# Chunked loading of x, reordered start-up matmuls, and a separate PSUM bank for each input-projection tile at the chunk boundary

A Trainium2 kernel in raw Bass, reviewed for correctness before it was run.

## The reference

~~~python
import numpy as np
import jax
import jax.numpy as jnp
def _softmax(x, axis=-1):
    return jax.nn.softmax(x, axis=axis)
def _gelu(x):
    return jax.nn.gelu(x, approximate=True)
def _silu(x):
    return jax.nn.silu(x)
def _sigmoid(x):
    return jax.nn.sigmoid(x)
def _layernorm(x, axis=-1, eps=1e-05):
    m = jnp.mean(x, axis=axis, keepdims=True)
    v = jnp.var(x, axis=axis, keepdims=True)
    return (x - m) / jnp.sqrt(v + eps)
def _scatter_add(tgt, idx, src, axis=0):
    return tgt.at[idx].add(src)
def _segment_sum(src, seg, n):
    return jax.ops.segment_sum(src, seg, n)
kernel_name = 'mk_cond_resid_d4_seqx_r4_45e015'
def setup_inputs(seed: int=0):
    np.random.seed(seed)
    _w = jnp.asarray
    def _rec_inputs():
        import jax
        import jax.numpy as jnp
        _rk = jax.random.key(seed)
        x = -0.000125 + 0.9999 * jax.random.normal(jax.random.fold_in(_rk, 1), (2, 1024, 256), jnp.float32)
        _lenS = 1024 - jax.random.randint(jax.random.fold_in(_rk, 7), (2,), 0, max(1, 1024 // 4) + 1, jnp.int32)
        _lenS2 = 1024 - jax.random.randint(jax.random.fold_in(_rk, 8), (2,), 0, max(1, 1024 // 4) + 1, jnp.int32)
        cond_1024 = 0.00782532 + 1.00527 * jax.random.normal(jax.random.fold_in(_rk, 11), (2, 256), jnp.float32)
        return (x, cond_1024)
    x, cond_1024 = _rec_inputs()
    def _L0_cond_setup():
        import jax, jax.numpy as jnp
        import numpy as np
        B, S, D = (8, 1024, 256)
        H = 16
        HD = D // H
        ACT_DIM = 256
        key = jax.random.key(seed)
        ks = jax.random.split(key, 10)
        s = 0.02
        return {'hidden_states': jax.random.normal(ks[0], (B, S, D), jnp.float32), 'activation': jax.random.normal(ks[1], (B, ACT_DIM), jnp.float32), 'W_q': jax.random.normal(ks[2], (D, D), jnp.float32) * s, 'b_q': jnp.zeros((D,), jnp.float32), 'W_kv': jax.random.normal(ks[3], (ACT_DIM, 2 * D), jnp.float32) * s, 'b_kv': jnp.zeros((2 * D,), jnp.float32), 'no_op_k': jax.random.normal(ks[4], (1, H, 1, HD), jnp.float32) * s, 'no_op_v': jax.random.normal(ks[5], (1, H, 1, HD), jnp.float32) * s, 'W_proj': jax.random.normal(ks[6], (D, D), jnp.float32) * s, 'b_proj': jnp.zeros((D,), jnp.float32)}
    _L0_cond_all = _L0_cond_setup()
    _L0_cond_in = {k: v for k, v in _L0_cond_all.items() if k in ('W_q', 'b_q', 'W_kv', 'b_kv', 'no_op_k', 'no_op_v', 'W_proj', 'b_proj')}
    del _L0_cond_all
    def _L1_cond_setup():
        import jax, jax.numpy as jnp
        import numpy as np
        TOP_K = 2
        N_EXPERTS = 8
        N_SHARED = 1
        EPS = 1e-09
        key = jax.random.key(seed)
        ks = jax.random.split(key, 10)
        B, T, d = (2, 512, 256)
        h_s, h_r, E = (512, 128, N_EXPERTS)
        return {'x': jax.random.normal(ks[0], (B, T, d), jnp.float32), 't_emb': jax.random.normal(ks[1], (B, d), jnp.float32), 'router_w': jax.random.normal(ks[2], (E, d), jnp.float32) * 0.01, 'router_t_w': jax.random.normal(ks[3], (E, d), jnp.float32) * 0.01, 'router_bias': jnp.zeros((E,), jnp.float32), 'sw1': jax.random.normal(ks[4], (h_s, d), jnp.float32) * 0.02, 'sw3': jax.random.normal(ks[5], (h_s, d), jnp.float32) * 0.02, 'sw2': jax.random.normal(ks[6], (d, h_s), jnp.float32) * 0.02, 'rw1': jax.random.normal(ks[7], (E, h_r, d), jnp.float32) * 0.02, 'rw2': jax.random.normal(ks[8], (E, d, h_r), jnp.float32) * 0.02}
    _L1_cond_all = _L1_cond_setup()
    _L1_cond_in = {k: v for k, v in _L1_cond_all.items() if k in ('router_w', 'router_t_w', 'router_bias', 'sw1', 'sw3', 'sw2', 'rw1', 'rw2')}
    del _L1_cond_all
    def _L2_cond_setup():
        import jax, jax.numpy as jnp
        import numpy as np
        B, N, D, C = (32, 64, 256, 256)
        key = jax.random.key(seed)
        k1, k2, k3, k4 = jax.random.split(key, 4)
        scale = 1.0 / np.sqrt(D)
        return {'encoded_utterance': jax.random.normal(k1, (B, D), dtype=jnp.float32), 'element_embeddings': jax.random.normal(k2, (B, N, D), dtype=jnp.float32), 'weight_matrix': jax.random.normal(k3, (2 * D, C), dtype=jnp.float32) * scale, 'W_proj': jax.random.normal(k4, (D, D), dtype=jnp.float32) * scale, 'b_proj': jnp.zeros((D,), dtype=jnp.float32)}
    _L2_cond_all = _L2_cond_setup()
    _L2_cond_in = {k: v for k, v in _L2_cond_all.items() if k in ('weight_matrix', 'W_proj', 'b_proj')}
    del _L2_cond_all
    def _L3_cond_setup():
        import jax, jax.numpy as jnp
        import numpy as np
        import math
        D = 256
        H = 256
        key = jax.random.key(seed)
        k1, k2, k3, k4 = jax.random.split(key, 4)
        x = jax.random.normal(k1, (64, 128, D), dtype=jnp.float32)
        h0 = jax.random.normal(k2, (64, H), dtype=jnp.float32)
        Wx = jax.random.normal(k3, (D, 4 * H), dtype=jnp.float32) / math.sqrt(D)
        Wh = jax.random.normal(k4, (H, 4 * H), dtype=jnp.float32) / math.sqrt(H)
        b = jnp.zeros((4 * H,), dtype=jnp.float32)
        return {'x': x, 'h0': h0, 'Wx': Wx, 'Wh': Wh, 'b': b}
    _L3_cond_all = _L3_cond_setup()
    _L3_cond_in = {k: v for k, v in _L3_cond_all.items() if k in ('Wx', 'Wh', 'b')}
    del _L3_cond_all
    return {'x': x, 'cond_1024': cond_1024, 'L0_cond_W_q': _L0_cond_in['W_q'], 'L0_cond_b_q': _L0_cond_in['b_q'], 'L0_cond_W_kv': _L0_cond_in['W_kv'], 'L0_cond_b_kv': _L0_cond_in['b_kv'], 'L0_cond_no_op_k': _L0_cond_in['no_op_k'], 'L0_cond_no_op_v': _L0_cond_in['no_op_v'], 'L0_cond_W_proj': _L0_cond_in['W_proj'], 'L0_cond_b_proj': _L0_cond_in['b_proj'], 'L1_cond_router_w': _L1_cond_in['router_w'], 'L1_cond_router_t_w': _L1_cond_in['router_t_w'], 'L1_cond_router_bias': _L1_cond_in['router_bias'], 'L1_cond_sw1': _L1_cond_in['sw1'], 'L1_cond_sw3': _L1_cond_in['sw3'], 'L1_cond_sw2': _L1_cond_in['sw2'], 'L1_cond_rw1': _L1_cond_in['rw1'], 'L1_cond_rw2': _L1_cond_in['rw2'], 'L2_cond_weight_matrix': _L2_cond_in['weight_matrix'], 'L2_cond_W_proj': _L2_cond_in['W_proj'], 'L2_cond_b_proj': _L2_cond_in['b_proj'], 'L3_cond_Wx': _L3_cond_in['Wx'], 'L3_cond_Wh': _L3_cond_in['Wh'], 'L3_cond_b': _L3_cond_in['b']}
def reference(x, cond_1024, L0_cond_W_q, L0_cond_b_q, L0_cond_W_kv, L0_cond_b_kv, L0_cond_no_op_k, L0_cond_no_op_v, L0_cond_W_proj, L0_cond_b_proj, L1_cond_router_w, L1_cond_router_t_w, L1_cond_router_bias, L1_cond_sw1, L1_cond_sw3, L1_cond_sw2, L1_cond_rw1, L1_cond_rw2, L2_cond_weight_matrix, L2_cond_W_proj, L2_cond_b_proj, L3_cond_Wx, L3_cond_Wh, L3_cond_b):
    import jax
    import jax.numpy as jnp
    def _L0_cond_ref(hidden_states, activation, W_q, b_q, W_kv, b_kv, no_op_k, no_op_v, W_proj, b_proj):
        import jax, jax.numpy as jnp
        import numpy as np
        B, S, D = (8, 1024, 256)
        H = 16
        HD = D // H
        ACT_DIM = 256
        b = hidden_states.shape[0]
        q = hidden_states @ W_q + b_q
        q = q.reshape(b, -1, H, HD).transpose(0, 2, 1, 3)
        kv = activation @ W_kv + b_kv
        k1, v1 = (kv[:, :D], kv[:, D:])
        k1 = k1.reshape(b, 1, H, HD).transpose(0, 2, 1, 3)
        v1 = v1.reshape(b, 1, H, HD).transpose(0, 2, 1, 3)
        k = jnp.concatenate([jnp.broadcast_to(no_op_k, (b, H, 1, HD)), k1], axis=2)
        v = jnp.concatenate([jnp.broadcast_to(no_op_v, (b, H, 1, HD)), v1], axis=2)
        scores = jnp.einsum('bhsd,bhkd->bhsk', q, k)
        w = jax.nn.softmax(scores, axis=-1)
        attn = jnp.einsum('bhsk,bhkd->bhsd', w, v)
        attn = attn.transpose(0, 2, 1, 3).reshape(b, -1, D)
        out = attn @ W_proj + b_proj
        return out
    def _L1_cond_ref(x, t_emb, router_w, router_t_w, router_bias, sw1, sw3, sw2, rw1, rw2):
        import jax, jax.numpy as jnp
        import numpy as np
        TOP_K = 2
        N_EXPERTS = 8
        N_SHARED = 1
        EPS = 1e-09
        B, T, C = x.shape
        N = B * T
        x_flat = x.reshape(N, C)
        shared_out = jnp.einsum('nh,dh->nd', jax.nn.silu(x_flat @ sw1.T) * (x_flat @ sw3.T), sw2)
        t_bias = t_emb @ router_t_w.T
        t_bias_flat = jnp.broadcast_to(t_bias[:, None, :], (B, T, N_EXPERTS)).reshape(N, N_EXPERTS)
        s = jax.nn.sigmoid((x_flat @ router_w.T + t_bias_flat).astype(jnp.float32))
        sel_scores = s + router_bias
        _, topk_idx = jax.lax.top_k(sel_scores, TOP_K)
        s_sel = jnp.take_along_axis(s, topk_idx, axis=1)
        denom = jnp.sum(s_sel, axis=1, keepdims=True)
        gates = jnp.where(denom > EPS, s_sel / (denom + EPS), 1.0 / TOP_K).astype(x.dtype)
        combine = jnp.sum(gates[:, :, None] * jax.nn.one_hot(topk_idx, N_EXPERTS, dtype=x.dtype), axis=1)
        H = jax.nn.gelu(jnp.einsum('nd,ehd->enh', x_flat, rw1), approximate=False)
        O = jnp.einsum('enh,edh->end', H, rw2)
        routed_out = jnp.einsum('end,ne->nd', O, combine)
        out = (shared_out + routed_out) / (N_SHARED + TOP_K)
        return out.reshape(B, T, C)
    def _L2_cond_ref(encoded_utterance, element_embeddings, weight_matrix, W_proj, b_proj):
        import jax, jax.numpy as jnp
        import numpy as np
        B, N, D, C = (32, 64, 256, 256)
        u = jax.nn.gelu(encoded_utterance @ W_proj + b_proj, approximate=False)
        W_u, W_e = (weight_matrix[:D], weight_matrix[D:])
        logits = (u @ W_u)[:, None, :] + jnp.einsum('bnd,dc->bnc', element_embeddings, W_e)
        return logits
    def _L3_cond_ref(x, h0, Wx, Wh, b):
        import jax, jax.numpy as jnp
        import numpy as np
        import math
        D = 256
        H = 256
        xz = jnp.einsum('ntd,dk->ntk', x, Wx) + b
        c0 = jnp.zeros_like(h0)
        def step(carry, xz_t):
            prev_h, prev_c = carry
            z = xz_t + prev_h @ Wh
            ai, af, ao, ag = jnp.split(z, 4, axis=1)
            i = jax.nn.sigmoid(ai)
            f = jax.nn.sigmoid(af)
            o = jax.nn.sigmoid(ao)
            g = jnp.tanh(ag)
            next_c = f * prev_c + i * g
            next_h = o * jnp.tanh(next_c)
            return ((next_h, next_c), next_h)
        _, hs = jax.lax.scan(step, (h0, c0), jnp.swapaxes(xz, 0, 1))
        return jnp.swapaxes(hs, 0, 1)
    x = x + _L0_cond_ref(x, cond_1024, L0_cond_W_q, L0_cond_b_q, L0_cond_W_kv, L0_cond_b_kv, L0_cond_no_op_k, L0_cond_no_op_v, L0_cond_W_proj, L0_cond_b_proj)
    x = x + _L1_cond_ref(x, cond_1024, L1_cond_router_w, L1_cond_router_t_w, L1_cond_router_bias, L1_cond_sw1, L1_cond_sw3, L1_cond_sw2, L1_cond_rw1, L1_cond_rw2)
    x = x + _L2_cond_ref(cond_1024, x, L2_cond_weight_matrix, L2_cond_W_proj, L2_cond_b_proj)
    x = x + _L3_cond_ref(x, cond_1024, L3_cond_Wx, L3_cond_Wh, L3_cond_b)
    return x
_drawn_inputs = setup_inputs
def setup_inputs(seed=0):
    import zlib
    import numpy as np
    out = dict(_drawn_inputs(seed))
    spreads = {'L0_cond_b_q': (0.0, 0.8),
     'L0_cond_b_kv': (0.0, 0.498),
     'L0_cond_b_proj': (0.0, 0.1),
     'L1_cond_router_bias': (0.0, 0.8),
     'L2_cond_b_proj': (0.0, 0.757),
     'L3_cond_b': (0.0, 2.0)}
    factors = {'L0_cond_W_q': 5.661,
     'L0_cond_no_op_k': 8.0,
     'L0_cond_no_op_v': 8.0,
     'L1_cond_router_w': 8.0,
     'L1_cond_router_t_w': 8.0,
     'L1_cond_sw1': 7.652,
     'L1_cond_sw3': 7.581,
     'L1_cond_sw2': 7.537,
     'L1_cond_rw1': 6.687,
     'L1_cond_rw2': 6.581,
     'L3_cond_Wh': 6.77}
    for name, (base, spread) in spreads.items():
        noise = np.random.default_rng([zlib.crc32(name.encode()), seed]).standard_normal(out[name].shape)
        drawn = base * np.exp(spread * noise) if base else spread * noise
        out[name] = jnp.asarray(drawn.astype(out[name].dtype))
    for name, factor in factors.items():
        out[name] = (out[name] * factor).astype(out[name].dtype)
    return out
~~~

## The kernel before

This version passed the check below.

Parts that the change does not touch are left out, as marked.

~~~python
from contextlib import ExitStack
import concourse.bass as bass
from concourse import mybir
F32 = mybir.dt.float32
ALU = mybir.AluOpType
ACT = mybir.ActivationFunctionType
AX = mybir.AxisListType
P = 128
B, T, D = 2, 1024, 256
C = D // P
HEADS = 16
HS = 512
MS = HS // P
E = 8
G4 = 4 * D
TOP_K = 2
EPS = 1e-9
CT = 256
CHUNKS = T // CT
NT = B * CT
Q = NT // P
HALVES = CT // P
XZ_COLS = 512
NXZ = Q * (G4 // XZ_COLS)
U_COLS = 64
Q_ORDER = tuple(range(0, Q, HALVES)) + tuple(q for q in range(Q) if q % HALVES)
LIN_BANKS = (4, 7)
U = 8
ITERS = T // U
HU = U // 2
J = 4
HC = D // J
GI, GF, GO, GC = 0, 1, 2, 3
CITERS = CT // U
STORES = 2
UPS = E + 2 * MS
UNITS = MS + E
OUTS = UNITS // 2
JOBS = UPS + C * OUTS
DOWN = 2 * UPS
SIDE_XZ = 2
assert HU == Q and C == 2 and JOBS + C + SIDE_XZ == CITERS
SMALL = {}
def _pack_small():
    at = 0
    for name, width in (("cond", C * B), ("b_q", C), ("b_kv", 2 * C), ("no_k", C), ("no_v", C),
                        ("b_proj", C), ("b_proj2", C), ("router", C * E), ("router_t", C * E),
                        ("router_bias", E), ("head", C * HEADS), ("before", E * E), ("ident", 16)):
        SMALL[name] = (at, at + width)
        at += width
    return at
N_SMALL = _pack_small()
def cond_stack_kernel(nc, x, small, wkv, wq, wproj, moe, wu, we, wproj2, wx, wh, bias_z, y):
    ctx = ExitStack()
    with ctx:
        def sb(name, shape):
            return ctx.enter_context(nc.sbuf_tensor(name, shape, F32))
        def sem(name):
            return ctx.enter_context(nc.semaphore(name))
        xz_dram = nc.dram_tensor("xz_scratch", (B, T, G4), F32).ap()
        comb_dram = nc.dram_tensor("comb_scratch", (CHUNKS, NT * E), F32).ap()
        small_sb = sb("small_sb", [P, N_SMALL])
        wkv_sb = sb("wkv_sb", [P, C, 2 * D])
        wq_sb = sb("wq_sb", [P, C, D])
        wproj_sb = sb("wproj_sb", [P, C, D])
        moe_sb = sb("moe_sb", [P, 2 * JOBS, P])
        wu_sb = sb("wu_sb", [P, C, D])
# ... lines 68 to 99 left out
        cond_out = sb("cond_out", [P, C, B])
        w1 = sb("w1", [HEADS, B, CT])
        x1 = sb("x1", [P, C, NT])
        x2 = sb("x2", [P, C, NT])
        x3 = sb("x3", [P, C, NT])
        s_in = sb("s_in", [P, Q, E])
        s_all = sb("s_all", [P, Q, E])
# ... lines 107 to 124 left out
        gate_in = sb("gate_in", [P, NT])
        hidden = sb("hidden", [P, UNITS, NT])
        xz_sb = sb("xz_sb", [P, Q, G4])
        staged = sb("staged", [P, 2, 4, D])
        blocks = sb("blocks", [P, 2, P])
        h_ring = sb("h_ring", [P, U, C, B])
        if_act = sb("if_act", [P, 2, 2, C * B, 2])
        o_act = sb("o_act", [P, 2, C * B])
        bank = [ctx.enter_context(nc.psum_tensor(f"bank{n}", [P, 512], F32)) for n in range(8)]
        t_if_b = bank[3][:, 0:3 * HC].rearrange("p (g c r) -> p g c r", g=3, r=32)
        t_c_b = bank[4][:, 0:HC].rearrange("p (c r) -> p c r", r=32)
        cell_b = bank[5][:, 0:4 * C * B].rearrange("p (v q k) -> p v q k", v=2, k=2)
        g_pairs = bank[6][:, 0:4 * C * B].rearrange("p (v q k) -> p v q k", v=2, k=2)
        c_tanh = bank[6][:, 4 * C * B:6 * C * B].rearrange("p (v q) -> p v q", v=2)
        small_in = sem("small_in")
        x_in = sem("x_in")
        w_in = {n: sem(f"{n}_in") for n in ("wkv", "wq", "wproj", "up", "down", "wu", "we", "wproj2",
                                            "wx", "wh", "bias_z")}
        kv_made = sem("kv_made")
        kv_out = sem("kv_out")
        diff_made = sem("diff_made")
        heads_made = sem("heads_made")
        u_made = sem("u_made")
        u_out = sem("u_out")
        rep_made = sem("rep_made")
        score_made = sem("score_made")
        score_out = sem("score_out")
        value_made = sem("value_made")
        value_out = sem("value_out")
        term_made = sem("term_made")
        term_out = sem("term_out")
# ... lines 156 to 212 left out
        def _(sp):
            sp.dma_start(small_sb[:, :], small).then_inc(small_in, 16)
            for name, dst, src in (("wkv", wkv_sb, wkv), ("wq", wq_sb, wq), ("wproj", wproj_sb, wproj),
                                   ("up", moe_sb[:, 0:DOWN, :], moe[:, 0:DOWN, :]),
                                   ("down", moe_sb[:, DOWN:, :], moe[:, DOWN:, :]), ("we", we_sb, we),
                                   ("wx", wx_sb, wx), ("bias_z", bias_z_sb, bias_z), ("wh", wh_sb, wh)):
                sp.dma_start(dst[:], src).then_inc(w_in[name], 16)
            def keep_gates(m):
                sp.wait_ge(comb_out, m + 1)
# ... lines 222 to 227 left out
            def gate_inputs(m):
                rows = [sp.snap(m * CT + half * P) for half in range(HALVES)]
                tiles = [sp.snap(m * NXZ + 2 * (at + 1)) for at in range(Q)]
                for at, q in enumerate(Q_ORDER):
                    b, half = q // HALVES, q % HALVES
                    sp.wait_ge(xz_out, tiles[at])
                    if half == 0:
                        for n in range(2):
                            sp.dma_start(staged[b * HU:(b + 1) * HU, n, :, :].rearrange("p g d -> p (g d)"),
                                         xz_sb[n * HU:(n + 1) * HU, q, :]).then_inc(staged_in[n], 16)
                    sp.dma_start(xz_dram[b, bass.ds(rows[half], P), :],
                                 xz_sb[:, q, :]).then_inc(xz_stored[q], 16)
            def gate_inputs_stored(m):
                stored = sp.snap(m * 16 + 32)
# ... lines 242 to 248 left out
            def bring(used, n, block_):
                sp.wait_ge(block_used[n], used)
                sp.dma_start(blocks[:, n, :], moe_sb[:, bass.ds(block_, 1), :].rearrange("p a n -> p (a n)")
                             ).then_inc(block_in[n], 16)
            def rounds(i, first, length, job=None):
                with sp.Fori(0, length) as k:
                    at = [sp.snap(i * CT + k * U + (first * U + U + n * HU)) for n in range(2)]
# ... lines 256 to 264 left out
            def store(i, piece):
# ... lines 266 to 268 left out
                sp.dma_start(y[:, :, :, bass.ds(at, per_store * U)],
                             stream[:, :, :, bass.ds(at, per_store * U)]).then_inc(y_stored, 16)
            keep_gates(0)
            sp.wait_ge(comb_stored, 32)
            spread(0)
            for m in range(1, CHUNKS):
                keep_gates(m)
            sp.wait_ge(w_in["up"], 16)
            for n in range(2):
                bring(1, n, n)
            sp.wait_ge(staged_clear, 1)
            gate_inputs(0)
            with sp.Fori(0, CHUNKS - 1) as i:
                chunk_, scaled = sp.snap(i + 1), sp.snap(i * E + E)
                gate_inputs_stored(i)
                sp.wait_ge(w_in["down"], 16)
                sp.wait_ge(comb_stored, 16 * (CHUNKS + 1))
                sp.wait_ge(expert_out, scaled)
                spread(chunk_)
# ... lines 288 to 301 left out
            for piece in range(STORES):
                rounds(CHUNKS - 1, piece * per_store, per_store - piece)
                store(CHUNKS - 1, piece)
            sp.wait_ge(y_stored, 16 * STORES * CHUNKS)
        @block.gpsimd
        def _(pool):
# ... lines 308 to 317 left out
            pool.memset(staged[:, :, :, :], 0.0).then_inc(staged_clear, 1)
            with pool.Fori(0, CHUNKS) as i:
                pool.wait_ge(x1_out, i * C + C)
                pool.tensor_copy(stream[:, :, :, bass.ds(i * CT, CT)],
                                 x1[:, :, :].rearrange("p c (b t) -> p c b t", b=B)).then_inc(x1_kept, 1)
            def keep(m):
                pool.wait_ge(x3_out, m * (C * B) + C * B)
                pool.tensor_copy(stream[:, :, :, bass.ds(m * CT, CT)],
                                 x3[:, :, :].rearrange("p c (b t) -> p c b t", b=B)).then_inc(x3_kept, 1)
            def add(m, it):
                pool.wait_ge(x3_kept, m + 2)
                pool.wait_ge(hid, it * U + U + 1)
                out = stream[:, :, :, bass.ds(it * U, U)].rearrange("p c b t -> p (c b) t")
                pool.tensor_tensor(out, out, h_ring[:, :, :, :].rearrange("p u c b -> p (c b) u"),
                                   ALU.add).then_inc(added, 1)
            keep(0)
            with pool.Fori(0, CHUNKS - 1) as i:
                with pool.Fori(0, CITERS) as k:
                    add(i, i * CITERS + k)
                keep(i + 1)
            with pool.Fori(0, CITERS) as k:
                add(CHUNKS - 1, k + (CHUNKS - 1) * CITERS)
        @block.scalar
        def _(act):
            act.dma_start(wproj2_sb[:], wproj2).then_inc(w_in["wproj2"], 16)
            act.dma_start(wu_sb[:], wu).then_inc(w_in["wu"], 16)
            act.dma_start(stream[:, :, :, :], x).then_inc(x_in, 16)
            act.wait_ge(small_in, 16)
            def weigh(i):
                act.wait_ge(d_made, i + 1)
                if i > 0:
                    act.wait_ge(attn_made, i * C)
                for b in range(B):
                    nc.scalar.activation(w1[:, b, :], bank[0][0:HEADS, b * CT:(b + 1) * CT], ACT.Sigmoid,
                                         bias=score_b[:, b:b + 1]).then_inc(w1_out, 1)
            def gate(i):
                act.wait_ge(s_in_out, i + 1)
                if i > 0:
                    act.wait_ge(comb_out, i)
                nc.scalar.activation(s_all[:, :, :].rearrange("p q e -> p (q e)"),
                                     s_in[:, :, :].rearrange("p q e -> p (q e)"), ACT.Sigmoid).then_inc(s_out, 1)
            def shared_gate(m):
                act.wait_ge(up_made, m + 1)
                if m >= 2:
                    act.wait_ge(gated_out, m - 1)
                nc.scalar.activation(sig[:, m % 2, :], bank[4 + 2 * (m % 2)][:, :],
                                     ACT.Sigmoid).then_inc(sig_out, 1)
            act.wait_ge(score_out, 2)
            weigh(0)
            gate(0)
# ... lines 368 to 375 left out
            weigh(3)
            act.wait_ge(u_made, 1)
            for m in range(C):
                nc.scalar.activation(u_act[:, m, :], bank[3][:, U_COLS + m * B:U_COLS + (m + 1) * B], ACT.Gelu,
                                     bias=b_proj2[:, m:m + 1]).then_inc(u_out, 1)
            for e in range(E):
                act.wait_ge(hid_made, e + 1)
                nc.scalar.activation(hidden[:, MS + e, :], bank[4 + e % 4][:, :], ACT.Gelu).then_inc(gelu_out, 1)
            gate(3)
            def steps(it, side=None):
                begun = [act.snap(it * U + u + 2) for u in range(U)]
                for u in range(U):
                    if side and u in side:
                        side[u]()
                    par, now = u % 2, begun[u]
                    act.wait_ge(t_if, now)
                    nc.scalar.activation(if_act[:, par, :, :, 0], t_if_b[:, 0:2, :, 0:B],
                                         ACT.Sigmoid).then_inc(a_if, 1)
                    act.wait_ge(t_c, now)
                    nc.scalar.activation(g_pairs[:, par, :, 1], t_c_b[:, :, 0:B], ACT.Tanh).then_inc(a_c, 1)
                    act.wait_ge(t_o, now)
                    nc.scalar.activation(o_act[:, par, :], t_if_b[:, 2, :, 0:B], ACT.Sigmoid).then_inc(a_o, 1)
                    act.wait_ge(cell, now)
                    nc.scalar.activation(c_tanh[:, par, :], cell_b[:, par, :, 1],
                                         ACT.Tanh).then_inc(cell_tanh, 1)
            act.preload_act_table_set("sigmoid_and_others")
            with act.Fori(0, CHUNKS - 1) as i:
                with act.Fori(0, E) as e:
                    def take_expert():
                        act.wait_ge(block_used[1], i * JOBS + e + 2)
                        nc.scalar.activation(hidden[:, bass.ds(e + MS, 1), :].rearrange("p a n -> p (a n)"),
                                             bank[7][:, :], ACT.Copy).then_inc(expert_taken, 1)
                    steps(i * CITERS + e, {U - 1: take_expert})
                act.wait_ge(expert_taken, i * E + E + 1)
                nc.scalar.activation(hidden[:, MS:UNITS, :], hidden[:, MS:UNITS, :],
                                     ACT.Gelu).then_inc(side_gelu, 1)
                act.preload_act_table_set("sigmoid_and_others")
                with act.Fori(0, MS) as m:
                    def take_gate():
                        act.wait_ge(block_used[1], i * JOBS + m * 2 + (E + 2))
                        nc.scalar.activation(gate_in[:, :], bank[7][:, :], ACT.Copy).then_inc(gate_taken, 1)
                    def side_sigmoid():
                        act.wait_ge(gate_taken, i * MS + m + 1)
                        nc.scalar.activation(sig[:, 0, :], gate_in[:, :], ACT.Sigmoid).then_inc(side_sig, 1)
                    steps(i * CITERS + m * 2 + E, {U - 1: take_gate})
                    steps(i * CITERS + m * 2 + (E + 1), {0: side_sigmoid})
                with act.Fori(0, CITERS - UPS) as k:
                    steps(i * CITERS + k + UPS)
            with act.Fori(0, CITERS) as k:
                steps(k + (CHUNKS - 1) * CITERS)
        @block.vector
        def _(dve):
# ... lines 428 to 436 left out
            nc.vector.tensor_tensor(k_diff[:, :, :], kv[:, 0:C, :], pairs(no_k), ALU.subtract).then_inc(diff_made, 1)
            nc.vector.tensor_tensor(v_diff[:, :, :], kv[:, C:2 * C, :], pairs(no_v),
                                    ALU.subtract).then_inc(diff_made, 1)
            dve.wait_ge(diff_made, 2)
            for dst, src in ((k_heads, k_diff), (v_heads, v_diff)):
                for m in range(C):
                    nc.vector.tensor_tensor(dst[:, m, :, :],
                                            head[:, m, :].unsqueeze(1).to_broadcast([P, B, HEADS]),
                                            src[:, m, :].unsqueeze(2).to_broadcast([P, B, HEADS]),
                                            ALU.mult).then_inc(heads_made, 1)
            dve.wait_ge(score_made, 1)
            nc.vector.tensor_copy(score_w[:, :, :, :].rearrange("p c b h -> p (c b h)"),
                                  bank[1][:, 0:C * B * HEADS]).then_inc(score_out, 1)
            nc.vector.tensor_copy(score_b[:, :], bank[2][0:HEADS, 0:B]).then_inc(score_out, 1)
            dve.wait_ge(value_made, 1)
            nc.vector.tensor_copy(value_w[:, :, :].rearrange("h b d -> h (b d)"),
                                  bank[3][0:HEADS, :]).then_inc(value_out, 1)
            dve.wait_ge(value_made, 2)
            nc.vector.tensor_tensor(attn_b[:, :], bank[4][:, 0:C], b_proj, ALU.add).then_inc(value_out, 1)
            dve.wait_ge(value_out, 2)
            dve.wait_ge(x_in, 16)
            def attended(i):
                dve.wait_ge(x1_kept, i + 1)
                if i > 0:
                    dve.wait_ge(route_made, i)
                for c in range(C):
                    dve.wait_ge(attn_made, i * C + c + 1)
                    nc.vector.scalar_tensor_tensor(
                        out=x1[:, c, :].rearrange("p (b t) -> p b t", b=B),
                        in0=bank[1 + c][:, :].rearrange("p (b t) -> p b t", b=B), scalar=attn_b[:, c:c + 1],
                        in1=stream[:, c, :, i * CT:(i + 1) * CT], op0=ALU.add, op1=ALU.add).then_inc(x1_out, 1)
            def route(i):
                if i == 0:
                    dve.wait_ge(term_made, 1)
                    nc.vector.tensor_copy(route_t[:, :, :].rearrange("p b e -> p (b e)"),
                                          bank[5][:, 0:B * E]).then_inc(term_out, 1)
                    dve.wait_ge(term_out, 1)
                else:
                    dve.wait_ge(s_out, i)
                dve.wait_ge(route_made, i + 1)
                nc.vector.tensor_tensor(
# ... lines 478 to 526 left out
            def layer2(m, c, src):
                nc.vector.scalar_tensor_tensor(out=x2[:, c, :].rearrange("p (b t) -> p b t", b=B),
                                               in0=src[:, :].rearrange("p (b t) -> p b t", b=B),
                                               scalar=1.0 / (1 + TOP_K),
                                               in1=stream[:, c, :, bass.ds(m * CT, CT)], op0=ALU.mult,
                                               op1=ALU.add).then_inc(x2_out, 1)
            def layer3(m, c, src):
                dve.wait_ge(x3_kept, m + 1)
                dve.wait_ge(lin_made, m * C + c + 1)
                for b in range(B):
                    cols = slice(b * CT, (b + 1) * CT)
                    nc.vector.scalar_tensor_tensor(out=x3[:, c, cols], in0=src[:, cols],
                                                   scalar=cond_out[:, c, b:b + 1], in1=x2[:, c, cols],
                                                   op0=ALU.add, op1=ALU.add).then_inc(x3_out, 1)
            def gate_inputs(m, first):
                for n in range(first, NXZ):
                    q, g = Q_ORDER[n // 2], n % 2
                    cols = slice(g * XZ_COLS, (g + 1) * XZ_COLS)
                    if g == 0:
                        dve.wait_ge(xz_stored[q], m * 16 + 16)
                    dve.wait_ge(xz_made, m * NXZ + n + 1)
                    nc.vector.tensor_tensor(xz_sb[:, q, cols], bank[n % 4][:, :], bias_z_sb[:, cols],
                                            ALU.add).then_inc(xz_out, 1)
            def scale_made(e):
                dve.wait_ge(gelu_out, e + 1)
                scale(e)
            attended(0)
            route(0)
            gates(0)
            shared_units(0)
            attended(1)
            shared_units(1)
            route(1)
            gates(1)
            shared_units(2)
            attended(2)
            shared_units(3)
# ... lines 564 to 575 left out
            gates(3)
            dve.wait_ge(x1_kept, CHUNKS + 1)
            for c in range(C):
                dve.wait_ge(moe_made, c + 1)
                layer2(0, c, bank[4 + c])
            dve.wait_ge(w_in["bias_z"], 16)
            dve.wait_ge(cond_done, 1)
            for c in range(C):
                layer3(0, c, bank[LIN_BANKS[c]])
            gate_inputs(0, 0)
            dve.wait_ge(xz_out, NXZ)
            nc.vector.memset(bank[0][:, :], 0.0).then_inc(t_if, 1)
            nc.vector.memset(bank[1][:, :], 0.0).then_inc(t_c, 1)
            nc.vector.memset(bank[2][:, :], 0.0).then_inc(t_o, 1)
            nc.vector.memset(bank[6][:, 0:6 * C * B], 0.0)
            nc.vector.memset(bank[5][:, 0:4 * C * B], 0.0).then_inc(cell, 1)
            nc.vector.tensor_copy(h_ring[:, U - 1, :, :], cond).then_inc(hid, 1)
            def steps(it, side=None):
                added_count = dve.snap(it + 1)
                count = [dve.snap(it * U + u + 1) for u in range(U)]
                for u in range(U):
# ... lines 597 to 619 left out
                    nc.vector.tensor_tensor(h_ring[:, u, :, :].rearrange("p c b -> p (c b)"), o_act[:, par, :],
                                            c_tanh[:, par, :], ALU.mult).then_inc(hid, 1)
            def job_made(i, k):
                dve.wait_ge(block_used[1], i * JOBS + k + 2)
            with dve.Fori(0, CHUNKS - 1) as i:
# ... lines 625 to 648 left out
                for c in range(C):
                    def take_out():
                        job_made(i, UPS + c * OUTS + OUTS - 1)
                        layer2(i + 1, c, bank[7])
                    first = UPS + c * OUTS
                    with dve.Fori(0, OUTS - 1) as k:
                        steps(i * CITERS + k + first)
                    steps(i * CITERS + first + OUTS - 1, {U - 1: take_out})
                for c in range(C):
                    steps(i * CITERS + JOBS + c, {U - 1: lambda: layer3(i + 1, c, bank[7])})
                with dve.Fori(0, SIDE_XZ) as g:
                    def take_xz():
                        dve.wait_ge(xz_stored[Q_ORDER[0]], i * 16 + 32)
                        dve.wait_ge(xz_made, i * NXZ + g + (NXZ + 1))
                        cols = bass.ds(g * XZ_COLS, XZ_COLS)
                        nc.vector.tensor_tensor(xz_sb[:, Q_ORDER[0], cols], bank[7][:, :],
                                                bias_z_sb[:, cols], ALU.add).then_inc(xz_out, 1)
                    steps(i * CITERS + g + (JOBS + C), {U - 1: take_xz})
                gate_inputs(i + 1, SIDE_XZ)
            with dve.Fori(0, CITERS) as k:
                steps(k + (CHUNKS - 1) * CITERS)
        @block.tensor
        def _(pe):
            pe.wait_ge(small_in, 16)
            pe.wait_ge(w_in["wkv"], 16)
            for m in range(2 * C):
                for c in range(C):
                    last = nc.tensor.matmul(bank[0][:, m * B:(m + 1) * B], wkv_sb[:, c, m * P:(m + 1) * P],
                                            cond[:, c, :], start=(c == 0), stop=(c == C - 1))
            last.then_inc(kv_made, 1)
            pe.wait_ge(w_in["wq"], 16)
            pe.wait_ge(heads_made, C)
            for c in range(C):
                for m in range(C):
                    nc.tensor.matmul(bank[1][:, c * B * HEADS:(c + 1) * B * HEADS],
                                     wq_sb[:, m, c * P:(c + 1) * P],
                                     k_heads[:, m, :, :].rearrange("p b h -> p (b h)"),
                                     start=(m == 0), stop=(m == C - 1))
            for b in range(B):
                for m in range(C):
                    last = nc.tensor.matmul(bank[2][0:HEADS, b:b + 1], k_heads[:, m, b, :], b_q[:, m:m + 1],
                                            start=(m == 0), stop=(m == C - 1))
            last.then_inc(score_made, 1)
            pe.wait_ge(w_in["wproj"], 16)
            pe.wait_ge(heads_made, 2 * C)
            for b in range(B):
                for m in range(C):
                    last = nc.tensor.matmul(bank[3][0:HEADS, b * D:(b + 1) * D], v_heads[:, m, b, :],
                                            wproj_sb[:, m, :], start=(m == 0), stop=(m == C - 1))
            last.then_inc(value_made, 1)
            for c in range(C):
                for m in range(C):
                    last = nc.tensor.matmul(bank[4][:, c:c + 1], wproj_sb[:, m, c * P:(c + 1) * P],
                                            no_v[:, m:m + 1], start=(m == 0), stop=(m == C - 1))
            last.then_inc(value_made, 1)
            def scores(i):
                if i > 0:
                    pe.wait_ge(w1_out, i * B)
                for b in range(B):
                    for c in range(C):
                        last = nc.tensor.matmul(bank[0][0:HEADS, b * CT:(b + 1) * CT], score_w[:, c, b, :],
                                                stream[:, c, b, i * CT:(i + 1) * CT],
                                                start=(c == 0), stop=(c == C - 1))
                last.then_inc(d_made, 1)
            def attend(i):
                pe.wait_ge(w1_out, i * B + B)
                if i > 0:
                    pe.wait_ge(x1_out, i * C)
                for c in range(C):
                    for b in range(B):
                        last = nc.tensor.matmul(bank[1 + c][:, b * CT:(b + 1) * CT],
                                                value_w[:, b, c * P:(c + 1) * P], w1[:, b, :],
                                                start=True, stop=True)
                    last.then_inc(attn_made, 1)
            def route(i):
# ... lines 724 to 726 left out
                for q in range(Q):
                    for c in range(C):
                        last = nc.tensor.matmul(bank[3][:, q * E:(q + 1) * E], x1[:, c, q * P:(q + 1) * P],
                                                router[:, c, :], start=(c == 0), stop=(c == C - 1))
                last.then_inc(route_made, 1)
            def shared_units(m):
# ... lines 733 to 735 left out
                for w in range(2):
                    for c in range(C):
                        last = nc.tensor.matmul(bank[pair + w][:, :].rearrange("p (b t) -> p b t", b=B),
                                                moe_sb[:, 2 * (E + 2 * m + w) + c, :], stream[:, c, :, 0:CT],
                                                start=(c == 0), stop=(c == C - 1))
                last.then_inc(up_made, 1)
            def expert_units(e):
                if e < 4:
                    pe.wait_ge(shared_out, MS - 1 if e < 2 else MS)
                else:
                    pe.wait_ge(gelu_out, e - 3)
                for c in range(C):
                    last = nc.tensor.matmul(bank[4 + e % 4][:, :].rearrange("p (b t) -> p b t", b=B),
                                            moe_sb[:, 2 * e + c, :], stream[:, c, :, 0:CT],
                                            start=(c == 0), stop=(c == C - 1))
                last.then_inc(hid_made, 1)
            pe.wait_ge(x_in, 16)
            pe.wait_ge(score_out, 2)
            scores(0)
            pe.wait_ge(rep_made, 1)
            for b in range(B):
                for c in range(C):
                    last = nc.tensor.matmul(bank[5][:, b * E:(b + 1) * E], cond_rep[:, c, b, :],
                                            router_t[:, c, :], start=(c == 0), stop=(c == C - 1))
            last.then_inc(term_made, 1)
            pe.wait_ge(value_out, 2)
            attend(0)
            route(0)
            scores(1)
            pe.wait_ge(w_in["up"], 16)
            pe.wait_ge(x1_kept, 2)
            pe.wait_ge(term_out, 1)
            shared_units(0)
            attend(1)
            shared_units(1)
# ... lines 771 to 777 left out
            pe.wait_ge(s_in_out, 3)
            pe.wait_ge(w_in["wproj2"], 16)
            for m in range(C):
                for c in range(C):
                    last = nc.tensor.matmul(bank[3][:, U_COLS + m * B:U_COLS + (m + 1) * B],
                                            wproj2_sb[:, c, m * P:(m + 1) * P],
                                            cond[:, c, :], start=(c == 0), stop=(c == C - 1))
            last.then_inc(u_made, 1)
            expert_units(0)
            attend(3)
            expert_units(1)
            pe.wait_ge(w_in["wu"], 16)
            pe.wait_ge(u_out, C)
            for c in range(C):
                for m in range(C):
                    last = nc.tensor.matmul(bank[3][:, U_COLS + (C + c) * B:U_COLS + (C + c + 1) * B],
                                            wu_sb[:, m, c * P:(c + 1) * P],
                                            u_act[:, m, :], start=(m == 0), stop=(m == C - 1))
            last.then_inc(cond_made, 1)
# ... lines 797 to 801 left out
            for e in range(5, E):
                expert_units(e)
            pe.wait_ge(w_in["down"], 16)
            pe.wait_ge(shared_out, MS)
            pe.wait_ge(gelu_out, 6)
            for c in range(C):
                for k in range(UNITS):
                    if c == 0 and k >= MS:
                        pe.wait_ge(expert_out, k - MS + 1)
                    last = nc.tensor.matmul(bank[4 + c][:, :], moe_sb[:, DOWN + c * UNITS + k, :],
                                            hidden[:, k, :], start=(k == 0), stop=(k == UNITS - 1))
                last.then_inc(moe_made, 1)
            def gate_inputs(m, first):
                for n in range(first, NXZ):
                    q, g = Q_ORDER[n // 2], n % 2
                    if n >= 4:
                        pe.wait_ge(xz_out, m * NXZ + n - 3)
                    for c in range(C):
                        last = nc.tensor.matmul(bank[n % 4][:, :], x3[:, c, q * P:(q + 1) * P],
                                                wx_sb[:, c, g * XZ_COLS:(g + 1) * XZ_COLS],
                                                start=(c == 0), stop=(c == C - 1))
                    last.then_inc(xz_made, 1)
            pe.wait_ge(w_in["we"], 16)
            pe.wait_ge(w_in["wx"], 16)
            pe.wait_ge(s_in_out, CHUNKS)
            pe.wait_ge(x2_out, C)
            for c in range(C):
                for k in range(C):
                    last = nc.tensor.matmul(bank[LIN_BANKS[c]][:, :], we_sb[:, k, c * P:(c + 1) * P],
                                            x2[:, k, :], start=(k == 0), stop=(k == C - 1))
                last.then_inc(lin_made, 1)
            pe.wait_ge(x3_out, C * B)
            gate_inputs(0, 0)
            wh_v = wh_sb[:, :, :].rearrange("p c (g j m) -> p c g j m", g=4, j=J)
            staged_v = staged[:, :, :, :].rearrange("p n g (j m) -> p n g j m", j=J)
            groups = ((bank[0], GI, GF + 1, z_if, t_if), (bank[1], GC, GC + 1, z_c, t_c),
                      (bank[2], GO, GO + 1, z_o, t_o))
            pe.wait_ge(w_in["wh"], 16)
            def steps(it, side=None):
                count = [pe.snap(it * U + u + 1) for u in range(U)]
                both = pe.snap(it * (16 * B) + 16 * B)
                for u in range(U):
# ... lines 844 to 846 left out
                    for z, g0, g1, _, taken in groups:
                        pe.wait_ge(taken, now)
                        for j in range(J):
                            last = nc.tensor.matmul(
                                z[32 * j:32 * j + B, 0:(g1 - g0) * HC].rearrange("p (g m) -> p g m", m=HC),
                                ident[:, k:k + HU + 1:HU], staged_v[:, n, g0:g1, j, :],
# ... lines 853 to 855 left out
                    if side:
                        side(u)
                    pe.wait_ge(hid, now)
                    for z, g0, g1, made, _ in groups:
                        for c in range(C):
# ... lines 861 to 880 left out
            with pe.Fori(0, CHUNKS - 1) as i:
# ... lines 882 to 913 left out
                    def x2_ready():
                        pe.wait_ge(x2_out, i * C + 2 * C)
                        if c > 0:
                            pe.wait_ge(x3_out, i * (C * B) + (C * B + c * B))
                    steps(i * CITERS + JOBS + c, lambda u: job(
                        u, lambda n: we_sb[:, n, c * P:(c + 1) * P],
                        lambda n, tile: x2[:, n, tile * P:(tile + 1) * P], ready=x2_ready, made=lin_made))
                with pe.Fori(0, SIDE_XZ) as g:
                    def x3_ready():
                        pe.wait_ge(x3_out, i * (C * B) + 2 * C * B)
                        pe.wait_ge(xz_out, i * NXZ + g + NXZ)
                    steps(i * CITERS + g + (JOBS + C), lambda u: job(
                        u, lambda n: x3[:, n, Q_ORDER[0] * P:(Q_ORDER[0] + 1) * P],
                        lambda n, tile: wx_sb[:, n, bass.ds(g * XZ_COLS + tile * P, P)],
                        ready=x3_ready, made=xz_made))
                pe.wait_ge(hid, i * CT + CT + 1)
                gate_inputs(i + 1, SIDE_XZ)
                pe.wait_ge(xz_out, i * NXZ + 2 * NXZ)
            with pe.Fori(0, CITERS) as k:
                steps(k + (CHUNKS - 1) * CITERS)
_INS = ("x", "small", "wkv", "wq", "wproj", "moe", "wu", "we", "wproj2", "wx",
        "wh", "bias_z")
def kernel(**inputs):
    import numpy as np
    import concourse.bacc as bacc
    from concourse.bass_utils import run_bass_kernel_spmd
    a = {k: np.asarray(v) for k, v in inputs.items()}
    def fold_rows(w):
        n = w.shape[1]
        return w.reshape(4, 2, 32, n).transpose(0, 2, 1, 3).reshape(P, C, n)
    def fold_cols(w):
        n = w.shape[0]
        return w.reshape(n, 4, 2, 32).transpose(0, 2, 1, 3).reshape(n, D)
# ... lines 947 to 950 left out
    f = np.float32
    heads = (np.arange(D)[:, None] // (D // HEADS) == np.arange(HEADS)[None, :]).astype(f)
    before = (np.arange(E)[None, :] < np.arange(E)[:, None]).astype(f).reshape(1, E * E)
    parts = {
# ... lines 955 to 957 left out
        "no_k": vector(a["L0_cond_no_op_k"].reshape(-1)),
        "no_v": vector(a["L0_cond_no_op_v"].reshape(-1)),
        "b_proj": fold_rows(a["L0_cond_b_proj"].reshape(D, 1)),
        "b_proj2": vector(a["L2_cond_b_proj"]),
# ... lines 962 to 994 left out
    for name in _INS:
        v = np.ascontiguousarray(arrays[name])
        feed[f"in_{name}"] = v
        args.append(nc.dram_tensor(f"in_{name}", v.shape, mybir.dt.from_np(v.dtype), kind="ExternalInput").ap())
    args.append(nc.dram_tensor("out_y", (P, C, B, T), F32, kind="ExternalOutput").ap())
# ... lines 1000 to 1005 left out
~~~

## The change

The change shortens the start of the kernel and the pause between chunks. The load of `x` becomes one DMA and one semaphore per chunk, the sigmoid table is loaded early, and the first chunk's scores are issued before the value-side matmuls. At each chunk boundary the six remaining LSTM input-projection tiles get six different PSUM banks, listed in `XZ_BANKS`. TensorE can then issue them without waiting for evacuations, start the first before the last recurrent step ends, and enter the next chunk before the last two tiles are evacuated.

~~~diff
--- before.py
+++ after.py
@@ -23,8 +23,9 @@
 XZ_COLS = 512
 NXZ = Q * (G4 // XZ_COLS)
 U_COLS = 64
 Q_ORDER = tuple(range(0, Q, HALVES)) + tuple(q for q in range(Q) if q % HALVES)
+XZ_BANKS = (7, 0, 1, 2, 3, 4)
 LIN_BANKS = (4, 7)
 U = 8
 ITERS = T // U
 HU = U // 2
@@ -136,9 +137,9 @@
         cell_b = bank[5][:, 0:4 * C * B].rearrange("p (v q k) -> p v q k", v=2, k=2)
         g_pairs = bank[6][:, 0:4 * C * B].rearrange("p (v q k) -> p v q k", v=2, k=2)
         c_tanh = bank[6][:, 4 * C * B:6 * C * B].rearrange("p (v q) -> p v q", v=2)
         small_in = sem("small_in")
-        x_in = sem("x_in")
+        x_in = [sem(f"x_in{i}") for i in range(CHUNKS)]
         w_in = {n: sem(f"{n}_in") for n in ("wkv", "wq", "wproj", "up", "down", "wu", "we", "wproj2",
                                             "wx", "wh", "bias_z")}
         kv_made = sem("kv_made")
         kv_out = sem("kv_out")
@@ -338,11 +339,15 @@
             with pool.Fori(0, CITERS) as k:
                 add(CHUNKS - 1, k + (CHUNKS - 1) * CITERS)
         @block.scalar
         def _(act):
-            act.dma_start(wproj2_sb[:], wproj2).then_inc(w_in["wproj2"], 16)
-            act.dma_start(wu_sb[:], wu).then_inc(w_in["wu"], 16)
-            act.dma_start(stream[:, :, :, :], x).then_inc(x_in, 16)
+            for i in range(CHUNKS):
+                times = slice(i * CT, (i + 1) * CT)
+                act.dma_start(stream[:, :, :, times], x[:, :, :, times]).then_inc(x_in[i], 16)
+                if i == 0:
+                    act.dma_start(wproj2_sb[:], wproj2).then_inc(w_in["wproj2"], 16)
+                    act.dma_start(wu_sb[:], wu).then_inc(w_in["wu"], 16)
+            act.preload_act_table_set("sigmoid_and_others")
             act.wait_ge(small_in, 16)
             def weigh(i):
                 act.wait_ge(d_made, i + 1)
                 if i > 0:
@@ -453,13 +458,13 @@
                                   bank[3][0:HEADS, :]).then_inc(value_out, 1)
             dve.wait_ge(value_made, 2)
             nc.vector.tensor_tensor(attn_b[:, :], bank[4][:, 0:C], b_proj, ALU.add).then_inc(value_out, 1)
             dve.wait_ge(value_out, 2)
-            dve.wait_ge(x_in, 16)
             def attended(i):
                 dve.wait_ge(x1_kept, i + 1)
                 if i > 0:
                     dve.wait_ge(route_made, i)
+                dve.wait_ge(x_in[i], 16)
                 for c in range(C):
                     dve.wait_ge(attn_made, i * C + c + 1)
                     nc.vector.scalar_tensor_tensor(
                         out=x1[:, c, :].rearrange("p (b t) -> p b t", b=B),
@@ -539,14 +544,15 @@
                                                    scalar=cond_out[:, c, b:b + 1], in1=x2[:, c, cols],
                                                    op0=ALU.add, op1=ALU.add).then_inc(x3_out, 1)
             def gate_inputs(m, first):
                 for n in range(first, NXZ):
+                    b = XZ_BANKS[n - first] if first else n % 4
                     q, g = Q_ORDER[n // 2], n % 2
                     cols = slice(g * XZ_COLS, (g + 1) * XZ_COLS)
                     if g == 0:
                         dve.wait_ge(xz_stored[q], m * 16 + 16)
                     dve.wait_ge(xz_made, m * NXZ + n + 1)
-                    nc.vector.tensor_tensor(xz_sb[:, q, cols], bank[n % 4][:, :], bias_z_sb[:, cols],
+                    nc.vector.tensor_tensor(xz_sb[:, q, cols], bank[b][:, :], bias_z_sb[:, cols],
                                             ALU.add).then_inc(xz_out, 1)
             def scale_made(e):
                 dve.wait_ge(gelu_out, e + 1)
                 scale(e)
@@ -688,21 +694,10 @@
                 for m in range(C):
                     last = nc.tensor.matmul(bank[2][0:HEADS, b:b + 1], k_heads[:, m, b, :], b_q[:, m:m + 1],
                                             start=(m == 0), stop=(m == C - 1))
             last.then_inc(score_made, 1)
-            pe.wait_ge(w_in["wproj"], 16)
-            pe.wait_ge(heads_made, 2 * C)
-            for b in range(B):
-                for m in range(C):
-                    last = nc.tensor.matmul(bank[3][0:HEADS, b * D:(b + 1) * D], v_heads[:, m, b, :],
-                                            wproj_sb[:, m, :], start=(m == 0), stop=(m == C - 1))
-            last.then_inc(value_made, 1)
-            for c in range(C):
-                for m in range(C):
-                    last = nc.tensor.matmul(bank[4][:, c:c + 1], wproj_sb[:, m, c * P:(c + 1) * P],
-                                            no_v[:, m:m + 1], start=(m == 0), stop=(m == C - 1))
-            last.then_inc(value_made, 1)
             def scores(i):
+                pe.wait_ge(x_in[i], 16)
                 if i > 0:
                     pe.wait_ge(w1_out, i * B)
                 for b in range(B):
                     for c in range(C):
@@ -748,11 +743,22 @@
                     last = nc.tensor.matmul(bank[4 + e % 4][:, :].rearrange("p (b t) -> p b t", b=B),
                                             moe_sb[:, 2 * e + c, :], stream[:, c, :, 0:CT],
                                             start=(c == 0), stop=(c == C - 1))
                 last.then_inc(hid_made, 1)
-            pe.wait_ge(x_in, 16)
             pe.wait_ge(score_out, 2)
             scores(0)
+            pe.wait_ge(w_in["wproj"], 16)
+            pe.wait_ge(heads_made, 2 * C)
+            for b in range(B):
+                for m in range(C):
+                    last = nc.tensor.matmul(bank[3][0:HEADS, b * D:(b + 1) * D], v_heads[:, m, b, :],
+                                            wproj_sb[:, m, :], start=(m == 0), stop=(m == C - 1))
+            last.then_inc(value_made, 1)
+            for c in range(C):
+                for m in range(C):
+                    last = nc.tensor.matmul(bank[4][:, c:c + 1], wproj_sb[:, m, c * P:(c + 1) * P],
+                                            no_v[:, m:m + 1], start=(m == 0), stop=(m == C - 1))
+            last.then_inc(value_made, 1)
             pe.wait_ge(rep_made, 1)
             for b in range(B):
                 for c in range(C):
                     last = nc.tensor.matmul(bank[5][:, b * E:(b + 1) * E], cond_rep[:, c, b, :],
@@ -813,12 +819,17 @@
                 last.then_inc(moe_made, 1)
             def gate_inputs(m, first):
                 for n in range(first, NXZ):
                     q, g = Q_ORDER[n // 2], n % 2
-                    if n >= 4:
+                    b = XZ_BANKS[n - first] if first else n % 4
+                    if first == 0 and n >= 4:
                         pe.wait_ge(xz_out, m * NXZ + n - 3)
+                    if first and n == first:
+                        pe.wait_ge(xz_out, m * NXZ + first)
+                    if first and n == first + 1:
+                        pe.wait_ge(hid, m * CT + 1)
                     for c in range(C):
-                        last = nc.tensor.matmul(bank[n % 4][:, :], x3[:, c, q * P:(q + 1) * P],
+                        last = nc.tensor.matmul(bank[b][:, :], x3[:, c, q * P:(q + 1) * P],
                                                 wx_sb[:, c, g * XZ_COLS:(g + 1) * XZ_COLS],
                                                 start=(c == 0), stop=(c == C - 1))
                     last.then_inc(xz_made, 1)
             pe.wait_ge(w_in["we"], 16)
@@ -925,11 +936,10 @@
                     steps(i * CITERS + g + (JOBS + C), lambda u: job(
                         u, lambda n: x3[:, n, Q_ORDER[0] * P:(Q_ORDER[0] + 1) * P],
                         lambda n, tile: wx_sb[:, n, bass.ds(g * XZ_COLS + tile * P, P)],
                         ready=x3_ready, made=xz_made))
-                pe.wait_ge(hid, i * CT + CT + 1)
                 gate_inputs(i + 1, SIDE_XZ)
-                pe.wait_ge(xz_out, i * NXZ + 2 * NXZ)
+                pe.wait_ge(xz_out, i * NXZ + (2 * NXZ - 2))
             with pe.Fori(0, CITERS) as k:
                 steps(k + (CHUNKS - 1) * CITERS)
 _INS = ("x", "small", "wkv", "wq", "wproj", "moe", "wu", "we", "wproj2", "wx",
         "wh", "bias_z")
~~~

## The check

The check is the build for the chip, then a run in the instruction-level simulator with its race detector on. The run must end, and the outputs must be finite and agree with the reference within bounds. The ways it can end:

A. it passes
B. a data race: two accesses to the same memory (SBUF, PSUM or DRAM) that nothing orders, a PSUM bank conflict among them
C. a semaphore race: a wait that different increments can meet, or an increment or clear that is not ordered with a wait and can change what the wait sees
D. deadlock or hang: instructions wait on each other for ever, whether the build finds the cycle, the simulator stops, or the run times out
E. NaN or inf turns up in an output or on the way
F. wrong values: finite, but they differ from the reference by more than the check allows
G. a read of memory that was never written or still holds another tile's data, or an access out of bounds
H. the build refuses the kernel: no space, an operand or instruction that the hardware rules do not allow, or a check of the builder such as low-precision accumulation
I. the chip stops the program with an error

## The review, before the run

**Boundary banks.** In the loop `first` is 2, so n = 2..7 use banks 7, 0, 1, 2, 3, 4. TensorE and VectorE compute the same index, `XZ_BANKS[n - first]`. Banks 5 and 6, which hold `cell_b`, `g_pairs` and `c_tanh`, are not touched.

**n = 2, bank 7.** The bank last held side tile g = 1, which `take_xz` reads. `pe.wait_ge(xz_out, m * NXZ + first)` with m = i+1 asks for 8(i+1)+2, exactly the count after both side tiles. `take_xz` needs only matmuls issued before this wait, so there is no cycle. `x3` was already waited for by `x3_ready`.

**n = 3..7, banks 0–4.** `pe.wait_ge(hid, m * CT + 1)` equals the old `i * CT + CT + 1`. The last `hid` follows VectorE's transposes out of banks 0–2. It also follows ScalarE's reads of banks 3 and 4, through the gate activations and the cell update. No bank repeats, so no wait between tiles is needed. VectorE reads each tile after `dve.wait_ge(xz_made, m * NXZ + n + 1)`.

**Leaving the boundary.** The wait is now `i * NXZ + (2 * NXZ - 2)` = 8m+6, which covers n = 0..5. Banks 7, 0, 1 and 2 have been evacuated, and these are all that TensorE writes in the next steps and side jobs.

Banks 3 and 4 may still be unread. Their next writer is VectorE, which transposes into `t_if_b` and `t_c_b` after its own reads for n = 6 and 7. ScalarE reads them only after `t_if` and `t_c`.

**Least trusted place.** That last pair is a write after a read on VectorE. The old wait for 8m+8 also ordered it through TensorE. Now no semaphore does:
- TensorE stops at 8m+6.
- The `staged` DMAs depend on at most 8m+4.

The start-up code has `dve.wait_ge(xz_out, NXZ)` before its memsets, which looks like protection for the same kind of hazard. The Trainium skill's VectorE page reports stale results for a same-engine read after write. It also says the next operation does not start until the pipe empties, so an earlier read should be done before a later write. A detector that wants a semaphore for this case too would report a data race.

**`staged` and `xz_sb`.** The DMAs for `staged` need only q = 0 and 2, the first four tiles. Step 7's `staged` reads precede its side job on TensorE, hence the `xz_out` that releases the DMA. Tiles q = 1 and 3 go to `xz_dram` under unchanged waits, and SP still has `gate_inputs_stored`. Overwrites of `xz_sb` still wait for `xz_stored[q]`.

**Chunked x.** Each `x_in[i]` has one DMA producer reaching 16. `scores(i)` and `attended(i)` both wait for it. GpSimd's write to chunk i follows `x1_out`, hence VectorE's wait. Later readers of `stream` wait for `x1_kept`. The slices are disjoint, and the y store already uses this access pattern.

**Moved value matmuls.** `scores(0)` needs `score_out` and `x_in[0]`. VectorE makes all four `heads_made` increments and both `score_out` increments before it waits for `value_made`, so no cycle arises. Scores use bank 0, whose kv contents were consumed before `heads_made`. Value matmuls use banks 3 and 4, and `attend(0)` still follows `value_out`.

**Data and numerics.** Unused rows of banks 0–2 hold finite projections, as before. The transposes rewrite the parts of banks 3 and 4 that ScalarE reads. The matmuls keep their start flags and the arithmetic is unchanged. Loading the sigmoid table early changes no result.

**Build.** Three more semaphores are a small addition. A use of the old scalar `x_in` in omitted code would break the build, but omitted parts are stated to be untouched.

Chances: A 57%, B 33%, C 2%, D 2%, E 1%, F 1%, G 1%, H 2%, I 1%.

Forecast: A

## The result

The version failed with a data race.

~~~text
RaceCondition: Single-core race (core 0)
WRITE(bank3) without proper synchronization with prior op READ(bank3) which is DVE instruction #1695, but this WRITE is only synchronized with DVE instructions through #1694.
Prior Instruction I-3029 : DVE TensorTensor wait:S[xz_made]>=R[DVE_tmp_3026] out=[dt.float32@xz_sb_set+3072:[[4096, 128], [1, 512]]] in=[dt.float32@bank3_set:[[512, 128], [1, 512]], dt.float32@bias_z_sb_set:[[1024, 128], [1, 512]]] op=AluOpType.add  update:S[xz_out]++1
Current Instruction I-1417 : DVE StreamTranspose wait:S[z_if]>=R[DVE_tmp_1414] out=[dt.float32@bank3_set:[[512, 128], [1, 128]]] in=[dt.float32@bank0_set:[[512, 128], [1, 128]]]  update:S[t_if]++1
~~~

## The repair

A later version passed the same check. Against the failing version:

~~~diff
--- before.py
+++ after.py
@@ -665,18 +665,19 @@
                 with dve.Fori(0, SIDE_XZ) as g:
                     def take_xz():
                         dve.wait_ge(xz_stored[Q_ORDER[0]], i * 16 + 32)
                         dve.wait_ge(xz_made, i * NXZ + g + (NXZ + 1))
                         cols = bass.ds(g * XZ_COLS, XZ_COLS)
                         nc.vector.tensor_tensor(xz_sb[:, Q_ORDER[0], cols], bank[7][:, :],
                                                 bias_z_sb[:, cols], ALU.add).then_inc(xz_out, 1)
                     steps(i * CITERS + g + (JOBS + C), {U - 1: take_xz})
                 gate_inputs(i + 1, SIDE_XZ)
+                dve.wait_ge(xz_out, i * NXZ + 2 * NXZ)
             with dve.Fori(0, CITERS) as k:
                 steps(k + (CHUNKS - 1) * CITERS)
         @block.tensor
         def _(pe):
             pe.wait_ge(small_in, 16)
             pe.wait_ge(w_in["wkv"], 16)
             for m in range(2 * C):
                 for c in range(C):
                     last = nc.tensor.matmul(bank[0][:, m * B:(m + 1) * B], wkv_sb[:, c, m * P:(m + 1) * P],
~~~

## Why

**The two instructions.** Both are on the Vector engine. The prior one is the `nc.vector.tensor_tensor` in `gate_inputs`, which reads `bank[b][:, :]`, adds `bias_z_sb` and writes `xz_sb`.

Its output starts at element 3072 of a 4096-element row. With G4 = 1024 that is q = 3, columns 0 to 511. `Q_ORDER` is (0, 2, 1, 3), so q = 3 with g = 0 is n = 6. At the boundary `first` is `SIDE_XZ` = 2, so `XZ_BANKS[n - first]` is `XZ_BANKS[4]` = 3. The read is the evacuation of tile 6 from bank 3.

The current one is a StreamTranspose from bank 0 into the first 128 columns of bank 3. That lies inside `t_if_b`, in a step of the next chunk. It waits for `z_if` from TensorE and increments `t_if`.

**What orders them.** Of the semaphore paths shown, the one that proves most runs from `xz_out`, through TensorE's wait at the boundary, to `z_if`; the path through the `staged` DMAs stops at a lower count. The wait is now `pe.wait_ge(xz_out, i * NXZ + (2 * NXZ - 2))`.

Count it for i = 0. The first chunk gives 8 increments and the two side tiles bring 10. Tiles n = 2 to 5 bring 14, tile 6 makes 15 and tile 7 makes 16. TensorE waits for 14, so the first `z_if` it signals afterwards proves the evacuations only through n = 5. This fits the message: the write is synchronised through #1694 and the read is #1695, the next instruction.

The old wait asked for 16, so `z_if` proved every evacuation. That wait served two engines. TensorE needs only banks 7, 0, 1 and 2 to be free, and 14 covers those. VectorE also relied on it before it rewrote bank 3, and the new count dropped that service. The six-bank map puts the two uncovered tiles into banks 3 and 4, which VectorE itself writes next. Program order on one engine did not satisfy the detector.

**The repair.** One line is added after `gate_inputs(i + 1, SIDE_XZ)` on VectorE: `dve.wait_ge(xz_out, i * NXZ + 2 * NXZ)`. For i = 0 it waits for 16, so VectorE starts no further step until tiles 6 and 7 have completed. It cannot block for ever on an increment still to come, because all 16 belong to VectorE instructions issued before it.

It cures the missing order: completion of the read becomes a condition of the later write. It also covers bank 4, where tile 7 stands in the same relation to the transpose into `t_c_b`. TensorE keeps its smaller wait and may still enter the next chunk early.

**What needed no change.** The repaired version differs by that one line and passes. The per-chunk `x_in` semaphores, the moved value matmuls, the early table load, the moved `hid` wait and the six-bank map therefore all stand as they are.

**Not settled.** The run stopped at the first race, so whether the bank 4 pair would also be reported is not run. The message does not name the trip of the chunk loop.

## On a chip

No harm on a chip is shown. The Trainium skill's page "VectorE: DVE Perf Modes" describes a pipeline drain between VectorE instructions. It warns that this is no visibility fence and that an instruction not held starts earlier, but the stale data it measures between two VectorE instructions comes from reads after writes, not from a write after a read as here. It is not a `PSUM_COLLISION` between engines either, since both accesses come from VectorE.

## The review in hindsight

The review named the cause and chose another letter. It found the exact pair, "VectorE, which transposes into `t_if_b` and `t_c_b` after its own reads for n = 6 and 7", and stated that "no semaphore does" order it, with the right counts. It even said that a detector wanting a semaphore there would report a data race.

The step that went wrong is "so an earlier read should be done before a later write". The forecast rested on it, as if the checker accepted engine order for this hazard; whether the sentence holds on a chip is not shown. The page it leaned on qualifies the drain: it calls it no visibility fence and says that an instruction not held starts earlier.

The code pointed the other way. The passing start-up code has `dve.wait_ge(xz_out, NXZ)` on VectorE directly before its memsets of banks 0 to 2, which VectorE had just read itself. That is the same write after read, guarded by a wait on the engine's own semaphore. The review saw this line, called it protection "for the same kind of hazard", and still gave B only 33%.

## What to carry to other kernels

When a wait on one engine is relaxed, list every engine that relied on it through later semaphores, not only the engine that executes it. Count what the smaller value still proves, and check each buffer of the uncovered instructions against its next writer, the same engine included. This race detector does not take program order on VectorE as ordering for a write after a read. A wait by that engine on its own completion semaphore satisfied it here.
